# A change to a kernel

A Trainium2 kernel in raw Bass for eight cores. Each change is traced through the code before it is run; then its result is given, and at the end why.

## The inputs

From the reference program:

~~~python
kernel_name = 'mk_sandwich_d1_jaxref_2048_5f0d7f'
def setup_inputs(seed: int = 0):
    np.random.seed(seed)
    _w = jnp.asarray
    def _L0_attn_setup():
        import jax, jax.numpy as jnp
        import numpy as np
        import math
        D = 256
        N = 2048
        B = 8
        N_PLUS_1 = 2048
        key = jax.random.key(seed)
        k1, k2, k3, k4, k5 = jax.random.split(key, 5)
        scale = 1.0 / math.sqrt(D)
        return {'Z_in': jax.random.normal(k1, (B, D + 1, N), dtype=jnp.float32), 'A_l': jax.random.normal(k2, (D, D), dtype=jnp.float32) * scale, 'r_l': jax.random.normal(k3, (1,), dtype=jnp.float32), 'B_l': jax.random.normal(k4, (D, D), dtype=jnp.float32) * scale, 'C_l': jax.random.normal(k5, (D, D), dtype=jnp.float32) * scale}
    _L0_attn_in = _L0_attn_setup()
    def _L0_ffn_setup():
        import jax, jax.numpy as jnp
        import numpy as np
        HIDDEN = 2048
        INTER = 5632
        B, S = (2, 2048)
        def _ternary(key, shape):
            return jax.random.randint(key, shape, -1, 2).astype(jnp.float32)
        key = jax.random.key(seed)
        ks = jax.random.split(key, 7)
        x = jax.random.normal(ks[0], (B, S, HIDDEN), dtype=jnp.float32)
        gate_w = _ternary(ks[1], (INTER, HIDDEN))
        up_w = _ternary(ks[2], (INTER, HIDDEN))
        down_w = _ternary(ks[3], (HIDDEN, INTER))
        gate_s = jax.random.uniform(ks[4], (INTER,), minval=0.01, maxval=0.1, dtype=jnp.float32)
        up_s = jax.random.uniform(ks[5], (INTER,), minval=0.01, maxval=0.1, dtype=jnp.float32)
        down_s = jax.random.uniform(ks[6], (HIDDEN,), minval=0.01, maxval=0.1, dtype=jnp.float32)
        return {'x': x, 'gate_w': gate_w, 'up_w': up_w, 'down_w': down_w, 'gate_s': gate_s, 'up_s': up_s, 'down_s': down_s}
    _L0_ffn_in = _L0_ffn_setup()
    _d = {
        "L0_attn_Z_in": _L0_attn_in["Z_in"],
        "L0_attn_A_l": _L0_attn_in["A_l"],
        "L0_attn_r_l": _L0_attn_in["r_l"],
        "L0_attn_B_l": _L0_attn_in["B_l"],
        "L0_attn_C_l": _L0_attn_in["C_l"],
        "L0_ffn_gate_w": _L0_ffn_in["gate_w"],
        "L0_ffn_up_w": _L0_ffn_in["up_w"],
        "L0_ffn_down_w": _L0_ffn_in["down_w"],
        "L0_ffn_gate_s": _L0_ffn_in["gate_s"],
        "L0_ffn_up_s": _L0_ffn_in["up_s"],
        "L0_ffn_down_s": _L0_ffn_in["down_s"],
    }
    _x0 = _d["L0_attn_Z_in"]
    _d["L0_attn_Z_in"] = jax.random.normal(jax.random.fold_in(jax.random.key(seed), 1), (4, 2048, 2048), dtype=_x0.dtype)
    del _x0
    return _d
~~~

## The kernel

This version passes the check below. Parts that the changes do not touch are left out, as marked.

~~~python
from contextlib import ExitStack
import numpy as np
import ml_dtypes
import concourse.bass as bass
import concourse.mybir as mybir
from concourse.bass_utils import run_bass_kernel_spmd
F32 = mybir.dt.float32
BF16 = mybir.dt.bfloat16
AF = mybir.ActivationFunctionType
ALU = mybir.AluOpType
AX = mybir.AxisListType
P = 128
D = 2048
R = 1024
DT = R // P
NT = D // P
MQ = 512
NQ = D // MQ
J = 256
II = 5632
IT = II // P
HT = D // P
EPS = 1e-5
ORD = [2, 3, 0, 1, 4, 5, 6, 7]
BLKS = [6] * 6 + [8]
BASE = [sum(BLKS[:b]) for b in range(len(BLKS))]
NB = len(BLKS)
WS = 3
HS = 10
NM = IT
# ... lines 31 to 35 left out
PROD = {1: (A11, B11), 2: (A12, B21), 3: (S4, B22), 4: (A22, T4),
        5: (S1, T1), 6: (S2, T2), 7: (S3, T3)}
FULL, HEAD, REST = range(3)
COLS = (slice(0, MQ), slice(0, MQ - P), slice(MQ - P, MQ))
EARLY = 2
C_RL, C_MK, C_OM, C_LM, C_GS, C_US = 0, 1, 9, 17, 18, 62
C_N = 106
def build_nc():
    nc = bass.Bass("TRN2", target_bir_lowering=False,
                   dynamic_dma_scratch_size=4096)
    t_x = nc.dram_tensor("x", [R, D], F32, kind="ExternalInput")
    t_xf = nc.dram_tensor("xcol", [DT - 2, P, NT, P], F32, kind="ExternalInput")
    t_xtop = nc.dram_tensor("xtop", [J, D], F32, kind="ExternalInput")
    t_bc = nc.dram_tensor("bc", [P, 3, 2, J], F32, kind="ExternalInput")
    t_cpk = nc.dram_tensor("cpk", [P, C_N], F32, kind="ExternalInput")
    t_idm = nc.dram_tensor("idm", [P, 2, P], BF16, kind="ExternalInput")
    t_gu = nc.dram_tensor("gu", [NM, P, 4, R], F32, kind="ExternalInput")
    t_dw = nc.dram_tensor("dw", [2, IT, P, 2, MQ], F32, kind="ExternalInput")
    t_ds = nc.dram_tensor("dsr", [P, D], F32, kind="ExternalInput")
    t_y = nc.dram_tensor("y", [R, D], F32, kind="ExternalOutput")
    t_c21 = nc.dram_tensor("c21", [4, P, R], F32, kind="Internal")
    es = ExitStack()
    glob = ExitStack()
    def sb(name, shape, dtype=F32, stack=glob):
        return stack.enter_context(nc.sbuf_tensor(name, shape, dtype))
    cpk = sb("cpks", [P, C_N])
    idm = sb("idms", [P, 2, P], BF16)
    eps_c = sb("eps_c", [P, 1])
# ... lines 64 to 83 left out
    cN = sb("cN", [P, DT])
# ... lines 85 to 91 left out
    wsq = sb("wsq", [P, DT])
    vw = sb("vw", [P, DT])
    lnW = sb("lnW", [P, DT])
    rW = sb("rW", [P, DT])
    bW = sb("bW", [P, DT])
    nmW = sb("nmW", [P, DT])
    wpart = sb("wpart", [P, 2, NQ])
    qpart = sb("qpart", [P, 2, NQ])
    def views(size, *groups):
        out = []
        for group in groups:
            with ExitStack() as s:
                out.append([sb(n, sh, dt, s) for n, sh, dt in group])
        sb(f"hold{nc.sbuf_base}", [P, size // 4])
        return out
# ... lines 107 to 114 left out
     (x1r, junk, _, accl), (_, dwm), (_, wx, tmpe, wse)) = views(
# ... lines 116 to 130 left out
    ((xf, xT, xr), (wr, ws, sg, dwr, dS), (_, dwl), (_, dsB)) = views(
        70656,
        [("xf", [P, 3, NT, P], F32), ("xT", [P, 3, NT, P], BF16),
         ("xr", [P, 4, D], F32)],
        [("wr", [P, WS, 4, R], BF16), ("ws", [P, 2, 2, R], BF16),
         ("sg", [P, 4, MQ], BF16), ("dwr", [P, 2, 6, 2, MQ], BF16),
# ... lines 137 to 141 left out
    ps = psum.enter_context(nc.psum_tensor("ps", [P, 8, MQ], F32))
    GB = (6, 7)
    def t0_bank(k):
        return {5: 2, 6: 1}.get(k, k % 4)
    XT_D = (0, 1, 4, 5, 6, 7)
    def xc_by(i, nt=NT - 1):
        k = XT_D.index(i)
        return 4 * k + nt // 4 + 1
    def lt_by(i):
        return a_lt, 2 * i + 2
    def sem(name):
        return es.enter_context(nc.semaphore(name))
# ... lines 154 to 160 left out
    d_c, d_cl = sem("d_c"), sem("d_cl")
    d_ds, d_xo6, d_xo7 = sem("d_ds"), sem("d_xo6"), sem("d_xo7")
    d_ya = sem("d_ya")
    d_y = [sem(f"d_y{k}") for k in range(4)]
    d_xf = [sem(f"d_xf{s}") for s in range(3)]
    g_own, g_mu, p_mu, v_mb = (sem(n) for n in (
        "g_own", "g_mu", "p_mu", "v_mb"))
# ... lines 168 to 171 left out
    p_p, p_d = sem("p_p"), sem("p_d")
    v_eps, v_idle, v_own, v_mv, v_g, v_nb, v_xn, v_v, v_att = (
        sem(n) for n in ("v_eps", "v_idle", "v_own", "v_mv", "v_g", "v_nb",
                         "v_xn", "v_v", "v_att"))
    v_xt, v_st, v_nmu, v_ss, v_epi, v_va, v_x1, v_vb, v_ng = (
        sem(n) for n in ("v_xt", "v_st", "v_nmu", "v_ss", "v_epi", "v_va",
                         "v_x1", "v_vb", "v_ng"))
    v_ts, v_ws, v_j, v_h, v_a = (sem(n) for n in (
        "v_ts", "v_ws", "v_j", "v_h", "v_a"))
    v_w4, v_dt, v_ds = sem("v_w4"), sem("v_dt"), sem("v_ds")
    v_p, v_sc, v_vw, v_bw, v_st6, v_st7 = (sem(n) for n in (
        "v_p", "v_sc", "v_vw", "v_bw", "v_st6", "v_st7"))
    a_own, a_rx, a_xn, a_v, a_att, a_xt, a_amx, a_cast, a_sd = (
        sem(n) for n in ("a_own", "a_rx", "a_xn", "a_v", "a_att",
                         "a_xt", "a_amx", "a_cast", "a_sd"))
    a_sq1, a_rn, a_sq2, a_r2, a_lnf, a_s, a_c = (sem(n) for n in (
        "a_sq1", "a_rn", "a_sq2", "a_r2", "a_lnf", "a_s", "a_c"))
    a_sqw, a_rw, a_nrm = sem("a_sqw"), sem("a_rw"), sem("a_nrm")
    a_st = sem("a_st")
    ATT_A = [(0, 2, 3, 5, 7), (0, 2, 3, 5, 7), (0, 2, 4, 6), (0, 2, 4, 6)]
    def att_by(n):
        on_a = sum(p in ATT_A[q] for q in range(4) for p in range(8)
                   if 8 * q + p <= n)
        if n % 8 in ATT_A[n // 8]:
            return a_att, on_a
        return v_att, n + 1 - on_a + (n == 31)
    def pair_bank(n):
        q, p = n // 8, n % 8
        return (4, 6, 0)[n % 3 if q < 2 else (p + 1) % 2]
    MIX = [(0, 0), (0, 1), (0, 2), (1, 0), (1, 1), (0, 3), (1, 2), (1, 3)]
    MIX += [(i, q) for i in range(2, DT) for q in range(NQ)]
    MIX_N = {t: k + 1 for k, t in enumerate(MIX)}
# ... lines 204 to 206 left out
    P_EARLY = [(2, 1, FULL), (2, 2, FULL), (0, 1, FULL), (1, 1, FULL),
# ... lines 208 to 211 left out
    P_N = {t: i + 1 for i, t in enumerate(P_EARLY)}
    def pn(m, k, c=FULL):
        if (m, k, c) in P_N:
            return P_N[m, k, c]
        n = len(P_EARLY)
        if k in (1, 2):
            return n + 7 * (m - 3) + {1: 4, 2: 6}[k]
        n += 7 * (m - 2)
        if m == NM - 1:
            return n + {6: 1, 5: 2, 7: 3, 4: 4, 3: 5}[k]
        return n + {6: 1, 5: 2, 7: 3, 4: 5, 3: 7}[k]
    C_EARLY = [(0, 1, FULL), (1, 1, FULL), (0, 6, HEAD), (1, 6, HEAD),
               (2, 1, FULL), (0, 7, HEAD), (1, 7, HEAD), (0, 6, REST),
               (1, 6, REST), (0, 7, REST), (1, 7, REST)]
    C_N_EARLY = {t: i + 1 for i, t in enumerate(C_EARLY)}
    def cn(m, k, c=FULL):
        if (m, k, c) in C_N_EARLY:
            return C_N_EARLY[m, k, c]
        return len(C_EARLY) + 3 * (m - 2) + {1: 0, 6: 1, 7: 2}[k]
    def tmp_of(m, k):
        if m < EARLY or (m, k) == (EARLY, 1):
            return tmpe[:, 3 * m + {1: 0, 6: 1, 7: 2}[k], :]
        return tmp[:, (3 * (m - 2) + {1: 0, 6: 1, 7: 2}[k] - 1) % 4, :]
    J_EARLY = [(0, 2, FULL), (1, 2, FULL), (0, 7, HEAD), (1, 7, HEAD),
               (0, 3, HEAD), (1, 3, HEAD), (0, 7, REST), (1, 7, REST),
               (0, 3, REST), (1, 3, REST), (2, 2, FULL)]
    J_N = {t: i + 1 for i, t in enumerate(J_EARLY)}
    def jn(m, k, c=FULL):
        if (m, k, c) in J_N:
            return J_N[m, k, c]
        n = len(J_EARLY)
        if k == 2:
            return n + 3 * (m - 3) + 2
        n += 3 * (m - 2)
        if m == NM - 1:
            return n + {7: 1, 3: 2}[k]
        return n + {7: 1, 3: 3}[k]
    H_EARLY = [(0, 0, FULL), (1, 1, HEAD), (1, 0, HEAD), (0, 1, HEAD),
               (1, 1, REST), (1, 0, REST), (0, 1, REST)]
    H_N = {t: i + 1 for i, t in enumerate(H_EARLY)}
    def hn(gi, h, c=REST):
        if gi < 2:
            return H_N[gi, h, FULL if (gi, h) == (0, 0) else c]
        return len(H_EARLY) + 4 * (gi // 2 - 1) + {
            (0, 0): 1, (1, 1): 2, (1, 0): 3, (0, 1): 4}[(gi % 2, h)]
    def wn(m, k):
        return 3 * m + k
    TS = (T1, T2, T3, T4)
    def tn(i, t):
        return 4 * (i - 4) + TS.index(t) + 1
    def banks_of(m):
        if m < EARLY:
            return m, 2 + m
        r = 2 * (m - 2)
        return (4, 6, 7)[r % 3], (4, 6, 7)[(r + 1) % 3]
    def bank_2(m):
        return (6, 7)[m] if m < EARLY else 5
    def w_by(m):
        if m == 3:
            return d_wx, 16
        return d_w[m % WS], 16 * (m // WS + (0 if m % WS == 0 and m > 3 else 1))
    def w_of(m):
        return wx[:, :, :] if m == 3 else wr[:, m % WS, :, :]
    LI_H = {2: (0, 0), 7: (1, 1), 4: (1, 0), 3: (0, 1)}
    LAST = DT - 1
    LB = NB - 1
    def blk_of(gi):
        return next(k for k in range(NB) if gi < BASE[k] + BLKS[k])
    def w_at(m, k):
        if k == S4 and m < EARLY:
            return wse[:, m, :]
        if k in (S1, S4):
            return ws[:, m % 2, 0, :]
        if k == S2:
            return ws[:, m % 2, 1, :]
        return w_of(m)[:, k, :]
    def dw_row(gi, hc):
        k = gi - BASE[LB]
        t = dwl[:, k] if k < 6 else dwm[:, k - 6]
        return t[:, hc % 2, hc // 2, :]
    def unit(m):
        b = blk_of(m)
        n = m - BASE[b]
        return None if b == 0 or n > 3 else 4 * (b - 1) + n
    STEPS = ((A11, B11), (A12, B21), (S2, T2), (S1, T1), (S3, T3), (S4, B22),
             (A22, T4))
    UNITS = 4 * LB
    STEP_V = {0: 1, 1: 2, 2: 3, 3: 4, 4: 5, 5: 6}
    def row(tt, lo=0, hi=D):
        if tt < 4:
            t = acch[:, tt, lo:hi]
        elif hi - lo == D:
            return accl[:, :, tt - 4, :]
        else:
            t = accl[:, lo // R, tt - 4, lo % R:lo % R + hi - lo]
        return halves(t) if hi - lo == D else t
    def halves(t):
        return t.rearrange("p (d c) -> p d c", d=2)
    def sync(e):
        def load_x(i):
            dt = ORD[i]
            e.dma_start(xr[:, i % 4, :],
                        t_x.ap()[dt * P:(dt + 1) * P, :]).then_inc(
                            d_xl[i % 4], 16)
        def store_x1(i):
            dt = ORD[i]
            e.wait_ge(v_x1, i + 1)
            e.dma_start(t_y.ap()[dt * P:(dt + 1) * P, :],
                        xr[:, i % 4, :]).then_inc(d_sp[i], 16)
        for k, (lo, hi) in enumerate([(0, R), (R, D)]):
            for jt in range(2):
                e.dma_start(xr[:, 2 + jt, lo:hi],
                            t_xtop.ap()[jt * P:(jt + 1) * P, lo:hi]).then_inc(
                                d_xt[jt][k], 16)
        e.wait_ge(d_xt[0][1], 16)
        load_x(0)
        e.dma_start(idm[:, :, :], t_idm.ap()).then_inc(d_idm, 16)
        e.dma_start(cpk[:, :], t_cpk.ap()).then_inc(d_cpk, 16)
        load_x(1)
        def load_xf(k):
            if k >= 3:
                e.wait_ge(v_xc, xc_by(XT_D[k - 3]))
            e.dma_start(xf[:, k % 3, :, :], t_xf.ap()[k]).then_inc(
                d_xf[k % 3], 16)
        load_xf(0)
        e.dma_start(stg[:, 2, :, :], t_bc.ap()[:, 2]).then_inc(d_amx, 16)
        load_xf(1)
        e.wait_ge(v_xn, 4)
# ... lines 340 to 353 left out
        e.wait_ge(p_p, pn(NM - 3, 3))
        e.dma_start(dsB[:, :], t_ds.ap()).then_inc(d_ds, 16)
        e.wait_ge(p_p, pn(NM - 1, 3))
        e.wait_ge(d_sp[6], 16)
        e.dma_start(x1r[:, 0, :], t_y.ap()[6 * P:7 * P, :]).then_inc(d_xo6, 16)
        e.wait_ge(d_c, 16 * UNITS)
        e.dma_start(accl[:, 0, :, :],
                    t_c21.ap().rearrange("t p c -> p t c")).then_inc(d_cl, 16)
        e.wait_ge(d_sp[7], 16)
        e.dma_start(x1r[:, 1, :], t_y.ap()[7 * P:8 * P, :]).then_inc(d_xo7, 16)
        for k in range(2):
            e.wait_ge(v_st6, k + 1)
            e.dma_start(t_y.ap()[6 * P:7 * P, k * R:(k + 1) * R],
                        row(6, k * R, (k + 1) * R)).then_inc(d_y[k], 16)
        for k in range(4):
            ks = slice(k * MQ, (k + 1) * MQ)
            e.wait_ge(v_st7, k + 1)
            e.dma_start(t_y.ap()[7 * P:8 * P, ks],
                        row(7, k * MQ, (k + 1) * MQ)).then_inc(d_y[k], 16)
        e.wait_ge(d_ya, 96)
        for k in range(4):
            e.wait_ge(d_y[k], 32 if k < 2 else 16)
    def gpsimd(e):
        own = [0]
        def mine(ins):
            own[0] += 1
            ins.then_inc(g_own, 1)
        def settle():
            e.wait_ge(g_own, own[0])
        def split(i):
# ... lines 384 to 394 left out
            settle()
            e.tensor_tensor(lo, mur[:, :], mid, ALU.subtract).then_inc(g_mu, 1)
        def load_w(m):
            e.dma_start(w_of(m), t_gu.ap()[m]).then_inc(w_by(m)[0], 16)
        def next_w(m):
            e.wait_ge(v_w4, m + 1)
            e.wait_ge(p_p, pn(m, 4, REST if m < EARLY else FULL))
            load_w(m + 3)
        def load_dw(b, j, p):
            gi = BASE[b] + 2 * p
            e.dma_start(
                dwr[:, j, 2 * p:2 * p + 2, :, :],
                t_dw.ap()[j, gi:gi + 2].rearrange(
                    "t p d c -> p t d c")).then_inc(d_dw[j], 16)
        def load_row(k):
            dst = dwl[:, k] if k < 6 else dwm[:, k - 6]
            e.dma_start(dst, t_dw.ap()[:, BASE[LB] + k].rearrange(
                "j p d c -> p j d c")).then_inc(d_dl[k // 6], 16)
        e.wait_ge(d_xt[0][0], 16)
        e.dma_start(bcb[:, :, :, :], t_bc.ap()[:, 0:2]).then_inc(d_bc, 16)
        split(0)
        split(1)
# ... lines 417 to 430 left out
        for m in range(2, NM):
# ... lines 432 to 434 left out
            if b:
# ... lines 436 to 444 left out
                elif b < LB and n < 4:
                    e.wait_ge(p_d, 7 * (4 * b - 2))
                    if n == 2:
                        load_dw(b, 0, 0)
# ... lines 449 to 451 left out
                elif b == LB and n < 7:
                    e.wait_ge(p_d, 7 * (4 * b - 2) if n < 4 else 28 * b)
                    for k in {2: (0,), 3: (1,), 4: (), 5: (2, 3, 4),
                              6: (5, 6, 7)}[n]:
# ... lines 456 to 460 left out
            if u is not None:
# ... lines 462 to 467 left out
                else:
                    e.dma_start(dst, stage[:, :, :],
                                accum_op=ALU.add).then_inc(d_c, 16)
        for tt in range(6):
            e.wait_ge(a_nrm, tt + 1)
            e.wait_ge(d_sp[ORD.index(tt)], 16)
            e.dma_start(halves(t_y.ap()[tt * P:(tt + 1) * P, :]), row(tt),
                        accum_op=ALU.add).then_inc(d_ya, 16)
    def tensor(e):
        def idle(n):
            for _ in range(n):
                e.matmul(ps[:, 3, :], att[:, NT - 1, 0:P],
                         att[:, NT - 1, 0:MQ], start=True, stop=True)
# ... lines 481 to 544 left out
        def t0(i, q):
            for nt in range(NT):
                t0_mm(i, q, nt)
# ... lines 548 to 664 left out
        def down_step(u, k):
            b, j, tp = u // 4, u % 4 // 2, u % 2
            first = j == 0 and tp == 0
            if k == 0:
                if first:
                    e.wait_ge(v_h, hn(BASE[b] + 4, 0))
                if tp == 0:
                    e.wait_ge(d_dw[j], 48 * (b + 1))
# ... lines 673 to 677 left out
            elif k == 1:
                if first:
                    e.wait_ge(v_h, hn(BASE[b] + 5, 0))
                if u:
                    e.wait_ge(v_a, 6 * u)
                else:
                    e.wait_ge(v_h, hn(1, 0))
                    e.wait_ge(v_j, jn(1, 3, REST))
            else:
# ... lines 687 to 690 left out
                elif first and k == 4:
                    e.wait_ge(v_ds, 4 * (3 * b + 2) + 4)
                e.wait_ge(v_a, 6 * u + k - 1)
            ka, kb = STEPS[k]
            for z in range(2):
                lo = (2 * tp + z) * P
                for p in range(3):
# ... lines 698 to 711 left out
                    t = e.matmul(
                        ps[:, 2 * (k % 2) + z, :], lhs[:, at:at + P], rhs,
                        start=(k in (0, 1, 3) and p == 0), stop=(p == 2),
                        skip_group_check=True)
            t.then_inc(p_d, 1)
        def down_mm(tt, gi, hc, bk):
            return e.matmul(
                ps[:, bk, :], hdn[:, gi % HS, tt * P:(tt + 1) * P],
                dw_row(gi, hc),
                start=(gi == BASE[LB]), stop=(gi == IT - 1))
        def down_needs(gi, tt):
            e.wait_ge(v_h, hn(gi, tt // 4))
            if tt == 0 and gi == BASE[LB]:
                e.wait_ge(d_dl[0], 96)
            if tt == 0 and gi == IT - 2:
                e.wait_ge(d_dl[1], 32)
# ... lines 728 to 742 left out
        for nt in range(NT):
# ... lines 744 to 746 left out
            if nt == 11:
                v_mm(2, (2, 3))
        def spread(i, q, lo, nt):
            if nt < lo:
                return
            at = -(-(nt - lo) * NT // (NT - lo))
            to = -(-(nt + 1 - lo) * NT // (NT - lo))
            for k in range(at, to):
                t0_mm(i, q, k)
# ... lines 756 to 818 left out
        for m in range(2, NM):
            u = unit(m)
            for k, (mm, kk) in enumerate(((m, 6), (m, 5), (m, 7), (m + 1, 1),
# ... lines 822 to 824 left out
                if u is not None:
                    down_step(u, k)
        e.wait_ge(a_st, UNITS)
        e.wait_ge(v_a, 6 * UNITS)
        for gi in range(BASE[LB], BASE[LB] + 6):
            down_needs(gi, 0)
# ... lines 831 to 834 left out
        for gi in (IT - 2, IT - 1):
            down_needs(gi, 0)
            for hc in range(4):
                t = down_mm(0, gi, hc, hc)
        t.then_inc(p_d, 1)
        for tt in range(1, DT):
            for hc in range(4):
# ... lines 842 to 845 left out
                                (v_j, jn(NM - 1, 3)))[hc])
                elif tt == 2:
                    e.wait_ge(v_a, 6 * UNITS + 1)
                else:
                    e.wait_ge(v_p, 2 * (tt - 3) + hc // 2 + 1)
                for gi in range(BASE[LB], IT):
                    if tt == 4 and hc == 0:
                        down_needs(gi, tt)
                    t = down_mm(tt, gi, hc, bk)
                t.then_inc(p_d, 1)
    def vector(e):
        own = [0]
        def mine(ins):
            own[0] += 1
            ins.then_inc(v_own, 1)
        def settle():
            e.wait_ge(v_own, own[0])
        def chunk(i, c):
            if c == 0:
                e.wait_ge(d_xl[i % 4], 16 * (i // 4 + 1))
                if i > 0:
                    e.wait_ge(v_nmu, i)
            e.bn_stats(bn6[:, c, :],
                       xr[:, i % 4, c * MQ:(c + 1) * MQ]).then_inc(v_st, 1)
        def ends(i):
# ... lines 871 to 880 left out
            if dt < 2:
# ... lines 882 to 888 left out
                e.scalar_tensor_tensor(
                    sS[:, dt:dt + 1], cpk[:, C_MK + dt:C_MK + dt + 1], rl,
                    sS[:, dt:dt + 1], ALU.mult, ALU.add).then_inc(v_ss, 1)
            else:
                if i == 0:
                    e.wait_ge(d_cpk, 16)
                e.tensor_tensor(
                    sS[:, dt:dt + 1], cpk[:, C_MK + dt:C_MK + dt + 1], rl,
                    ALU.mult).then_inc(v_ss, 1)
        def v_out(q, banks):
            e.wait_ge(p_v, 2 * q + 2)
            e.tensor_copy(V[:, 1, q * MQ:(q + 1) * MQ],
                          ps[:, banks[1], :]).then_inc(v_v, 1)
        def att_out(n):
# ... lines 903 to 910 left out
            if n == 31:
                e.wait_ge(v_att, att_by(n)[1] - 1)
                e.tensor_scalar(att[:, NT - 1, D - 1:D], att[:, NT - 1, D - 1:D],
                                cpk[:, C_LM:C_LM + 1], None,
                                ALU.mult).then_inc(v_att, 1)
        def xt_out(i):
            e.wait_ge(p_xt, 2 * i - 2)
            src = ps[:, 6:8, :].rearrange("p b c -> p (b c)")
            e.tensor_copy(xT[:, i % 3, 8:16, :],
                          src.rearrange("p (k c) -> p k c", c=P)).then_inc(
                              v_xt, 1)
        def center(i, quarters=(0, 1, 2, 3)):
# ... lines 923 to 933 left out
            e.tensor_tensor(
                xT[:, i % 3, lo:lo + 4 * n, :],
                xf[:, k % 3, lo:lo + 4 * n, :],
                nmu.unsqueeze(1).broadcast_to([P, 4 * n, P]),
                ALU.add).then_inc(v_xc, n)
        def mean_out(k):
            e.wait_ge(p_mu, k + 1)
            e.tensor_copy(mub[:, k, :], ps[:, 3, 0:P]).then_inc(v_mb, 1)
# ... lines 942 to 955 left out
        def norm_a_sum(i):
            dt = ORD[i]
            c = slice(dt, dt + 1)
            e.wait_ge(v_epi, MIX_N[(i, 3)])
            mine(e.reduce_sum(m1s[:, c], nacc[:, dt, :], AX.X))
            settle()
            mine(e.scalar_tensor_tensor(
                va[:, c], m1s[:, c], -1.0 / (D * D), m1s[:, c],
                ALU.mult, ALU.mult))
        def norm_a_var(i):
            dt = ORD[i]
            c = slice(dt, dt + 1)
            e.wait_ge(a_sq1, SQ1_N[(i, 1)])
            mine(e.reduce_sum(q1s[:, c], sq1[:, dt, :], AX.X))
            settle()
            e.scalar_tensor_tensor(
                va[:, c], q1s[:, c], 1.0 / D, va[:, c],
                ALU.mult, ALU.add).then_inc(v_va, 1)
        def x1(i):
            dt = ORD[i]
            c = slice(dt, dt + 1)
            e.wait_ge(a_rn, i + 1)
            e.scalar_tensor_tensor(
                xr[:, i % 4, :], vp[:, i % 2, :], rN[:, c], xr[:, i % 4, :],
                ALU.mult, ALU.add, accum_out=s2a[:, c]).then_inc(v_x1, 1)
# ... lines 981 to 994 left out
        def norm_b_bias(i):
            dt = ORD[i]
            c = slice(dt, dt + 1)
            e.wait_ge(a_r2, i + 1)
            e.scalar_tensor_tensor(
                ng2[:, c], s2a[:, c], -1.0 / D, r2[:, c],
                ALU.mult, ALU.mult).then_inc(v_ng, 1)
# ... lines 1002 to 1014 left out
        def gated(gi, h, q, src, cols=FULL):
            if gi < HS:
                e.wait_ge(v_x1, min(7 + gi // 4, 8))
            else:
                e.wait_ge(p_d, 28 * (blk_of(gi - HS) + 1))
            e.wait_ge(a_s, hn(gi, h, cols))
            at = COLS[cols]
            e.scalar_tensor_tensor(
                hdn[:, gi % HS, h * MQ + at.start:h * MQ + at.stop], src,
                cpk[:, C_US + gi:C_US + gi + 1], sg[:, q, at],
                ALU.mult, ALU.mult).then_inc(v_h, 1)
# ... lines 1026 to 1043 left out
        def join(m, k, cols=FULL):
            a_bk, b_bk = banks_of(m)
            at = COLS[cols]
            src = {2: 1, 7: 7, 3: 6}[k]
            bk = bank_2(m) if k == 2 else b_bk
            e.wait_ge(p_p, pn(m, 5 if k == 7 else k, cols))
            e.wait_ge(a_c, cn(m, src, cols))
            e.tensor_tensor(tmp_of(m, src)[:, at], tmp_of(m, src)[:, at],
                            ps[:, bk, at], ALU.add).then_inc(v_j, 1)
        def gated_join(m, k, cols=FULL):
            if m % 2:
                li, h = LI_H[k]
                at = COLS[cols]
                e.wait_ge(v_j, jn(m, k, cols))
                gated(2 * (m // 2) + li, h, 2 * li + h,
                      tmp_of(m, {2: 1, 7: 7, 3: 6}[k])[:, at], cols)
        def gated_last(m, cols=FULL):
            e.wait_ge(p_p, pn(m, 4, cols))
            gated(2 * (m // 2) + 1, 0, 2,
                  ps[:, banks_of(m)[0], COLS[cols]], cols)
# ... lines 1064 to 1338 left out
        gated_join(NM - 1, 3)
        def add(tt, lo, hi):
            at = row(tt, lo, hi).rearrange("p (a b) -> p a b", b=MQ)
            e.wait_ge(p_d, 7 * UNITS + 1 + 4 * (tt - 1) + hi // MQ)
            bk = 4 * (tt % 2)
            e.tensor_tensor(at, at, ps[:, bk + lo // MQ:bk + hi // MQ, :],
                            ALU.add).then_inc(v_p, 1)
        def scale(tt, lo, hi):
            at = row(tt, lo, hi)
            n = hi // R if tt < LAST else hi // MQ
            k = n - 1
            e.wait_ge(v_p, 2 * (tt - 1) + n)
            e.scalar_tensor_tensor(
                at, at, 1.0, dsB[:, lo:hi], ALU.mult,
                ALU.mult, accum_out=wpart[:, tt % 2, k:k + 1]).then_inc(v_sc, 1)
        def means(tt):
            c = slice(tt, tt + 1)
            mine(e.tensor_scalar_mul(nmW[:, c], wsum[:, c], -1.0 / D))
            mine(e.scalar_tensor_tensor(
                vw[:, c], wsum[:, c], -1.0 / (D * D), wsum[:, c],
                ALU.mult, ALU.mult))
        def joined(tt):
            n = 4 if tt == LAST else 2
            e.wait_ge(v_sc, 1 + 2 * (tt - 1) + n)
            mine(e.reduce_sum(wsum[:, tt:tt + 1], wpart[:, tt % 2, 0:n], AX.X))
            settle()
            means(tt)
        def variance(tt):
            c = slice(tt, tt + 1)
            settle()
            e.scalar_tensor_tensor(
                vw[:, c], wsq[:, c], 1.0 / D, vw[:, c],
                ALU.mult, ALU.add).then_inc(v_vw, 1)
        def bias(tt):
            c = slice(tt, tt + 1)
            e.wait_ge(a_rw, tt + 1)
            e.scalar_tensor_tensor(
                bW[:, c], nmW[:, c], rW[:, c], cN[:, c],
                ALU.mult, ALU.add).then_inc(v_bw, 1)
        def sum_x1(tt, lo, hi):
            return e.tensor_tensor(
                row(tt, lo, hi), row(tt, lo, hi), x1r[:, tt - 6, lo:hi],
                ALU.add)
        first = acch[:, 0, :].rearrange("p (a b) -> p a b", b=MQ)
        e.wait_ge(p_d, 7 * UNITS + 1)
        e.wait_ge(v_a, 6 * UNITS)
        e.tensor_tensor(first, first, ps[:, 0:4, :], ALU.add).then_inc(v_a, 1)
        e.wait_ge(d_ds, 16)
        e.wait_ge(v_a, 6 * UNITS + 1)
        e.scalar_tensor_tensor(
            acch[:, 0, :], acch[:, 0, :], 1.0, dsB[:, :], ALU.mult, ALU.mult,
            accum_out=wsum[:, 0:1]).then_inc(v_sc, 1)
        e.wait_ge(v_sc, 1)
        means(0)
        for tt in range(1, LAST):
            if tt == 4:
                e.wait_ge(d_cl, 16)
            add(tt, 0, R)
            scale(tt, 0, R)
            e.wait_ge(a_sqw, tt)
            variance(tt - 1)
            add(tt, R, D)
            bias(tt - 1)
            scale(tt, R, D)
            joined(tt)
        for k in range(2):
            add(LAST, k * MQ, (k + 1) * MQ)
            scale(LAST, k * MQ, (k + 1) * MQ)
        e.wait_ge(a_sqw, 7)
        variance(6)
        add(LAST, R, R + MQ)
        scale(LAST, R, R + MQ)
        bias(6)
        add(LAST, R + MQ, D)
        scale(LAST, R + MQ, D)
        joined(LAST)
        e.wait_ge(a_nrm, 7)
        e.wait_ge(d_xo6, 16)
        sum_x1(6, 0, R).then_inc(v_st6, 1)
        e.wait_ge(a_sqw, 11)
        mine(e.reduce_sum(wsq[:, LAST:DT], qpart[:, LAST % 2, :], AX.X))
        variance(LAST)
        bias(LAST)
        e.wait_ge(a_nrm, 8)
        sum_x1(6, R, D).then_inc(v_st6, 1)
        for k in range(4):
            e.wait_ge(a_nrm, 9 + k)
            if k == 0:
                e.wait_ge(d_xo7, 16)
            sum_x1(7, k * MQ, (k + 1) * MQ).then_inc(v_st7, 1)
    def scalar(e):
        own = [0]
        def mine(ins):
            own[0] += 1
            ins.then_inc(a_own, 1)
        def settle():
            e.wait_ge(a_own, own[0])
        def v_out(q, banks):
            e.wait_ge(p_v, 2 * q + 1)
            e.copy(V[:, 0, q * MQ:(q + 1) * MQ],
                   ps[:, banks[0], :]).then_inc(a_v, 1)
        def att_out(n):
            q, p = n // 8, n % 8
            if p not in ATT_A[q]:
                return
            bk = pair_bank(n)
            e.wait_ge(p_s, n + 1)
            e.activation(att[:, 2 * p:2 * p + 2, q * MQ:(q + 1) * MQ],
                         ps[:, bk:bk + 2, :], AF.Relu).then_inc(a_att, 1)
        def cast(i, half):
            dt = ORD[i]
            hs = slice(half * R, (half + 1) * R)
            if half == 0:
                e.wait_ge(v_nmu, i + 1)
                if i == 3:
                    e.wait_ge(p_xt, 2)
            e.activation(pc[:, hs], xr[:, i % 4, hs], AF.Identity,
                         bias=nmu1[:, dt:dt + 1]).then_inc(a_cast, 1)
        def sd(i):
            c = slice(ORD[i], ORD[i] + 1)
            e.wait_ge(v_nmu, i + 1)
            mine(e.activation(lnt1[:, c], mv1[:, ORD[i], 1:2], AF.Ln,
                              bias=eps_c[:, :]))
            settle()
            e.activation(sd1[:, c], lnt1[:, c], AF.Exp,
                         scale=0.5).then_inc(a_sd, 1)
        def xt_out(i):
            e.wait_ge(p_xt, 2 * i - 3)
            src = ps[:, 4:6, :].rearrange("p b c -> p (b c)")
            e.copy(xT[:, i % 3, 0:8, :],
                   src.rearrange("p (k c) -> p k c", c=P)).then_inc(a_xt, 1)
        def lt_out(i, g):
            b = 2 if (i, g) == (6, 0) else 6 if i == LAST else 4 + 2 * g
            dt = ORD[i]
            o = (dt % 4) * P
            c = 2 * (dt // 4) + g
            e.wait_ge(p_lt, 2 * i + g + 1)
            e.copy(bop[:, c, :, o:o + P],
                   ps[:, b:b + 2, :].rearrange(
                       "p b (k c) -> p (b k) c", c=P)).then_inc(a_lt, 1)
        def square1(i, half):
            dt = ORD[i]
            hs = slice(half * R, (half + 1) * R)
            e.wait_ge(v_epi, MIX_N[(i, 2 * half + 1)])
            if i >= 2:
                e.wait_ge(p_lt, 2 * i - 2)
            e.activation(lc[:, i % 2, hs], vp[:, i % 2, hs], AF.Square,
                         accum_out=sq1[:, dt, half:half + 1]).then_inc(
                             a_sq1, 1)
        def norm_a(i):
            c = slice(ORD[i], ORD[i] + 1)
            e.wait_ge(v_va, i + 1)
            mine(e.activation(lnA[:, c], va[:, c], AF.Ln, bias=e1[:, c]))
            settle()
            e.activation(rN[:, c], lnA[:, c], AF.Exp,
                         scale=-0.5).then_inc(a_rn, 1)
        def square2(i):
            c = slice(ORD[i], ORD[i] + 1)
            e.wait_ge(v_x1, i + 1)
            e.wait_ge(a_sq1, SQ1_N[(i, 1)])
            e.activation(lc[:, i % 2, :], xr[:, i % 4, :], AF.Square,
                         accum_out=q2a[:, c]).then_inc(a_sq2, 1)
        def norm_b(i):
            c = slice(ORD[i], ORD[i] + 1)
            e.wait_ge(v_vb, i + 1)
            mine(e.activation(lnB[:, c], vb[:, c], AF.Ln, bias=eps_c[:, :]))
            settle()
            e.activation(r2[:, c], lnB[:, c], AF.Exp,
                         scale=-0.5).then_inc(a_r2, 1)
            e.wait_ge(v_ng, i + 1)
            e.activation(lc[:, i % 2, :], xr[:, i % 4, :], AF.Identity,
                         scale=r2[:, c], bias=ng2[:, c]).then_inc(a_lnf, 1)
        def silu(gi, h, q, src, cols=FULL):
            if gi >= 2:
                e.wait_ge(v_h, hn(gi - 2, h))
            e.activation(sg[:, q, COLS[cols]], src, AF.Silu,
                         scale=cpk[:, C_GS + gi:C_GS + gi + 1]).then_inc(a_s, 1)
        def take(m, k, cols=FULL):
            at = COLS[cols]
            e.wait_ge(p_p, pn(m, k, cols))
            if cn(m, k) > len(C_EARLY) + 4:
                n = 3 * (m - 2) + {1: 0, 6: 1, 7: 2}[k] - 4
                m0, k0 = 2 + n // 3, (2, 3, 7)[n % 3]
                li, h = LI_H[k0]
                gi = 2 * (m0 // 2) + li
                e.wait_ge(v_h if m0 % 2 else a_s, hn(gi, h))
            e.copy(tmp_of(m, k)[:, at],
                   ps[:, banks_of(m)[0], at]).then_inc(a_c, 1)
        def joined(m, k, cols=FULL):
            if m % 2 == 0:
                li, h = LI_H[k]
                e.wait_ge(v_j, jn(m, k, cols))
                silu(2 * (m // 2) + li, h, 2 * li + h,
                     tmp_of(m, {2: 1, 7: 7, 3: 6}[k])[:, COLS[cols]], cols)
        def silu_last(m, cols=FULL):
            e.wait_ge(p_p, pn(m, 4, cols))
            silu(2 * (m // 2) + 1, 0, 2,
                 ps[:, banks_of(m)[0], COLS[cols]], cols)
# ... lines 1537 to 1544 left out
        for q in range(NQ):
            qs = slice(q * MQ, (q + 1) * MQ)
            e.activation(Xn[:, 1, qs], xr[:, 3, qs], AF.Identity,
                         scale=rx[:, 1:2], bias=nbx[:, :]).then_inc(a_xn, 1)
            if q == 1:
                v_out(0, (0, 1))
# ... lines 1551 to 1554 left out
        for p in range(8):
# ... lines 1556 to 1558 left out
            elif p == 6:
                e.wait_ge(d_amx, 16)
                e.copy(amixb[:, :, :], stg[:, 2, :, :]).then_inc(a_amx, 1)
        for p in range(8):
            att_out(16 + p)
# ... lines 1564 to 1625 left out
        for m in range(2, NM):
# ... lines 1627 to 1636 left out
            if u is not None:
                e.wait_ge(p_d, 7 * u + 7)
                if u:
                    e.wait_ge(d_c, 16 * u)
                e.copy(stage[:, :, :], ps[:, 0:2, :]).then_inc(a_st, 1)
        def squares(tt, k):
            ks = slice(0, D) if k is None else slice(k * MQ, (k + 1) * MQ)
            s = wsq[:, tt:tt + 1] if k is None else qpart[:, tt % 2, k:k + 1]
            e.wait_ge(v_sc, 1 + 2 * tt if k is None else 2 * tt + k)
            if tt:
                e.wait_ge(a_sqw, tt + (k or 0))
            e.activation(halves(junk[:, :]) if k is None else junk[:, ks],
                         row(tt, ks.start, ks.stop), AF.Square,
                         accum_out=s).then_inc(a_sqw, 1)
        def rstd(tt):
            c = slice(tt, tt + 1)
            e.wait_ge(v_vw, tt + 1)
            mine(e.activation(lnW[:, c], vw[:, c], AF.Ln, bias=eps_c[:, :]))
            settle()
            e.activation(rW[:, c], lnW[:, c], AF.Exp,
                         scale=-0.5).then_inc(a_rw, 1)
        def normed(tt, k):
            c = slice(tt, tt + 1)
            ks = slice(0, D) if k is None else slice(k * MQ, (k + 1) * MQ)
            e.wait_ge(v_bw, tt + 1)
            e.activation(row(tt, ks.start, ks.stop),
                         row(tt, ks.start, ks.stop), AF.Identity,
                         scale=rW[:, c], bias=bW[:, c]).then_inc(a_nrm, 1)
        squares(0, None)
        for tt in range(1, LAST):
            rstd(tt - 1)
            normed(tt - 1, None)
            squares(tt, None)
        def normed_half(k):
            c = slice(6, 7)
            at = row(6, k * R, (k + 1) * R)
            e.wait_ge(v_bw, 7)
            e.activation(at, at, AF.Identity, scale=rW[:, c],
                         bias=bW[:, c]).then_inc(a_nrm, 1)
        squares(LAST, 0)
        squares(LAST, 1)
        rstd(6)
        squares(LAST, 2)
        normed_half(0)
        squares(LAST, 3)
        normed_half(1)
        rstd(LAST)
        for k in range(4):
            normed(LAST, k)
    with nc.Block() as blk:
        blk.sync(sync)
        blk.gpsimd(gpsimd)
# ... lines 1689 to 1695 left out
def kernel(L0_attn_Z_in, L0_attn_A_l, L0_attn_r_l, L0_attn_B_l, L0_attn_C_l,
# ... lines 1697 to 1699 left out
    Z = np.asarray(L0_attn_Z_in, dtype=f32)
# ... lines 1701 to 1710 left out
    def pack_w(w):
        return w.T.reshape(HT, P, IT, P).transpose(2, 1, 0, 3).reshape(
            IT, P, D)
    def two(m):
        return m.reshape(2, P, J).transpose(1, 0, 2)
# ... lines 1716 to 1758 left out
~~~

## The check

Each version is built for the chip and then run in the instruction-level simulator with its race detector on. The run must end, and the outputs must be finite and agree with the reference within bounds. A version can fail by a data race, a semaphore race, a deadlock, NaN or inf, wrong values, a read of memory that it has not written, or a refusal by the build. The simulator fills memory that was never written with NaN and refuses most reads of bytes that still belong to an earlier tile.

## Change 1, to the kernel above

~~~diff
--- before.py
+++ after.py
@@ -97,6 +97,8 @@
     nmW = sb("nmW", [P, DT])
     wpart = sb("wpart", [P, 2, NQ])
     qpart = sb("qpart", [P, 2, NQ])
+    qsum = sb("qsum", [P, 1])
+    qeps = sb("qeps", [P, 2])
     def views(size, *groups):
         out = []
         for group in groups:
@@ -161,7 +163,7 @@
     d_c, d_cl = sem("d_c"), sem("d_cl")
     d_ds, d_xo6, d_xo7 = sem("d_ds"), sem("d_xo6"), sem("d_xo7")
     d_ya = sem("d_ya")
-    d_y = [sem(f"d_y{k}") for k in range(4)]
+    d_y = sem("d_y")
     d_xf = [sem(f"d_xf{s}") for s in range(3)]
     g_own, g_mu, p_mu, v_mb = (sem(n) for n in (
         "g_own", "g_mu", "p_mu", "v_mb"))
@@ -179,14 +181,16 @@
     v_ts, v_ws, v_j, v_h, v_a = (sem(n) for n in (
         "v_ts", "v_ws", "v_j", "v_h", "v_a"))
     v_w4, v_dt, v_ds = sem("v_w4"), sem("v_dt"), sem("v_ds")
-    v_p, v_sc, v_vw, v_bw, v_st6, v_st7 = (sem(n) for n in (
-        "v_p", "v_sc", "v_vw", "v_bw", "v_st6", "v_st7"))
+    v_p, v_sc, v_vw, v_n6, v_n7, v_fin = (sem(n) for n in (
+        "v_p", "v_sc", "v_vw", "v_n6", "v_n7", "v_fin"))
     a_own, a_rx, a_xn, a_v, a_att, a_xt, a_amx, a_cast, a_sd = (
         sem(n) for n in ("a_own", "a_rx", "a_xn", "a_v", "a_att",
                          "a_xt", "a_amx", "a_cast", "a_sd"))
     a_sq1, a_rn, a_sq2, a_r2, a_lnf, a_s, a_c = (sem(n) for n in (
         "a_sq1", "a_rn", "a_sq2", "a_r2", "a_lnf", "a_s", "a_c"))
-    a_sqw, a_rw, a_nrm = sem("a_sqw"), sem("a_rw"), sem("a_nrm")
+    a_sqw, a_rw, a_bw, a_nrm = (sem(n) for n in (
+        "a_sqw", "a_rw", "a_bw", "a_nrm"))
+    a_seed = sem("a_seed")
     a_st = sem("a_st")
     ATT_A = [(0, 2, 3, 5, 7), (0, 2, 3, 5, 7), (0, 2, 4, 6), (0, 2, 4, 6)]
     def att_by(n):
@@ -274,6 +278,9 @@
         return wx[:, :, :] if m == 3 else wr[:, m % WS, :, :]
     LI_H = {2: (0, 0), 7: (1, 1), 4: (1, 0), 3: (0, 1)}
     LAST = DT - 1
+    PIECES = ((0, R), (R, 3 * MQ), (3 * MQ, D))
+    FINAL = ((6, 0, R), (6, R, D), (LAST, 3 * MQ, D), (LAST, 0, MQ), (LAST, MQ, R),
+             (LAST, R, 3 * MQ))
     LB = NB - 1
     def blk_of(gi):
         return next(k for k in range(NB) if gi < BASE[k] + BLKS[k])
@@ -361,18 +368,12 @@
                     t_c21.ap().rearrange("t p c -> p t c")).then_inc(d_cl, 16)
         e.wait_ge(d_sp[7], 16)
         e.dma_start(x1r[:, 1, :], t_y.ap()[7 * P:8 * P, :]).then_inc(d_xo7, 16)
-        for k in range(2):
-            e.wait_ge(v_st6, k + 1)
-            e.dma_start(t_y.ap()[6 * P:7 * P, k * R:(k + 1) * R],
-                        row(6, k * R, (k + 1) * R)).then_inc(d_y[k], 16)
-        for k in range(4):
-            ks = slice(k * MQ, (k + 1) * MQ)
-            e.wait_ge(v_st7, k + 1)
-            e.dma_start(t_y.ap()[7 * P:8 * P, ks],
-                        row(7, k * MQ, (k + 1) * MQ)).then_inc(d_y[k], 16)
+        for n, (tt, lo, hi) in enumerate(FINAL):
+            e.wait_ge(v_fin, n + 1)
+            e.dma_start(t_y.ap()[tt * P:(tt + 1) * P, lo:hi],
+                        row(tt, lo, hi)).then_inc(d_y, 16)
         e.wait_ge(d_ya, 96)
-        for k in range(4):
-            e.wait_ge(d_y[k], 32 if k < 2 else 16)
+        e.wait_ge(d_y, 16 * len(FINAL))
     def gpsimd(e):
         own = [0]
         def mine(ins):
@@ -718,7 +719,9 @@
             return e.matmul(
                 ps[:, bk, :], hdn[:, gi % HS, tt * P:(tt + 1) * P],
                 dw_row(gi, hc),
-                start=(gi == BASE[LB]), stop=(gi == IT - 1))
+                start=(gi == BASE[LB] and not (tt == LAST and hc > 1)),
+                stop=(gi == IT - 1),
+                skip_group_check=(tt == LAST and hc > 1))
         def down_needs(gi, tt):
             e.wait_ge(v_h, hn(gi, tt // 4))
             if tt == 0 and gi == BASE[LB]:
@@ -846,6 +849,8 @@
                                 (v_j, jn(NM - 1, 3)))[hc])
                 elif tt == 2:
                     e.wait_ge(v_a, 6 * UNITS + 1)
+                elif tt == LAST and hc > 1:
+                    e.wait_ge(a_seed, hc - 1)
                 else:
                     e.wait_ge(v_p, 2 * (tt - 3) + hc // 2 + 1)
                 for gi in range(BASE[LB], IT):
@@ -1345,12 +1350,18 @@
                             ALU.add).then_inc(v_p, 1)
         def scale(tt, lo, hi):
             at = row(tt, lo, hi)
-            n = hi // R if tt < LAST else hi // MQ
-            k = n - 1
-            e.wait_ge(v_p, 2 * (tt - 1) + n)
+            k = hi // R - 1
+            e.wait_ge(v_p, 2 * (tt - 1) + k + 1)
             e.scalar_tensor_tensor(
                 at, at, 1.0, dsB[:, lo:hi], ALU.mult,
                 ALU.mult, accum_out=wpart[:, tt % 2, k:k + 1]).then_inc(v_sc, 1)
+        def scale_seeded(k):
+            lo, hi = PIECES[k]
+            e.wait_ge(p_d, 7 * UNITS + 1 + 4 * (LAST - 1) + hi // MQ)
+            e.scalar_tensor_tensor(
+                row(LAST, lo, hi), ps[:, 4 + lo // MQ, :], 1.0, dsB[:, lo:hi],
+                ALU.mult, ALU.mult,
+                accum_out=wpart[:, LAST % 2, k:k + 1]).then_inc(v_sc, 1)
         def means(tt):
             c = slice(tt, tt + 1)
             mine(e.tensor_scalar_mul(nmW[:, c], wsum[:, c], -1.0 / D))
@@ -1358,27 +1369,39 @@
                 vw[:, c], wsum[:, c], -1.0 / (D * D), wsum[:, c],
                 ALU.mult, ALU.mult))
         def joined(tt):
-            n = 4 if tt == LAST else 2
+            n = 3 if tt == LAST else 2
             e.wait_ge(v_sc, 1 + 2 * (tt - 1) + n)
             mine(e.reduce_sum(wsum[:, tt:tt + 1], wpart[:, tt % 2, 0:n], AX.X))
             settle()
             means(tt)
-        def variance(tt):
+        def known_squares(tt):
+            j = tt % 2
+            part = qpart[:, j, 0:1]
+            if tt == LAST:
+                e.wait_ge(a_sqw, 2 * tt + 2)
+                mine(e.tensor_tensor(qsum[:, :], part, qpart[:, j, 1:2],
+                                     ALU.add))
+                settle()
+                part = qsum[:, :]
+            else:
+                e.wait_ge(a_sqw, 2 * tt)
+            mine(e.tensor_scalar(qeps[:, j:j + 1], part, 1.0 / D, EPS,
+                                 ALU.mult, ALU.add))
+        def offset(tt):
             c = slice(tt, tt + 1)
             settle()
-            e.scalar_tensor_tensor(
-                vw[:, c], wsq[:, c], 1.0 / D, vw[:, c],
-                ALU.mult, ALU.add).then_inc(v_vw, 1)
-        def bias(tt):
+            e.tensor_tensor(vw[:, c], vw[:, c], qeps[:, tt % 2:tt % 2 + 1],
+                            ALU.add).then_inc(v_vw, 1)
+        def normed(tt, lo, hi, done):
             c = slice(tt, tt + 1)
-            e.wait_ge(a_rw, tt + 1)
-            e.scalar_tensor_tensor(
-                bW[:, c], nmW[:, c], rW[:, c], cN[:, c],
-                ALU.mult, ALU.add).then_inc(v_bw, 1)
+            at = row(tt, lo, hi)
+            e.wait_ge(a_bw, tt + 1)
+            e.tensor_scalar(at, at, rW[:, c], bW[:, c],
+                            ALU.mult, ALU.add).then_inc(done, 1)
         def sum_x1(tt, lo, hi):
-            return e.tensor_tensor(
-                row(tt, lo, hi), row(tt, lo, hi), x1r[:, tt - 6, lo:hi],
-                ALU.add)
+            at = row(tt, lo, hi)
+            e.tensor_tensor(at, at, x1r[:, tt - 6, lo:hi], ALU.add).then_inc(
+                v_fin, 1)
         first = acch[:, 0, :].rearrange("p (a b) -> p a b", b=MQ)
         e.wait_ge(p_d, 7 * UNITS + 1)
         e.wait_ge(v_a, 6 * UNITS)
@@ -1390,42 +1413,38 @@
             accum_out=wsum[:, 0:1]).then_inc(v_sc, 1)
         e.wait_ge(v_sc, 1)
         means(0)
+        settle()
+        e.tensor_scalar(vw[:, 0:1], vw[:, 0:1], EPS, None, ALU.add).then_inc(
+            v_vw, 1)
         for tt in range(1, LAST):
             if tt == 4:
                 e.wait_ge(d_cl, 16)
-            add(tt, 0, R)
-            scale(tt, 0, R)
-            e.wait_ge(a_sqw, tt)
-            variance(tt - 1)
-            add(tt, R, D)
-            bias(tt - 1)
-            scale(tt, R, D)
+            for lo, hi in ((0, R), (R, D)):
+                add(tt, lo, hi)
+                scale(tt, lo, hi)
+            known_squares(tt)
             joined(tt)
-        for k in range(2):
-            add(LAST, k * MQ, (k + 1) * MQ)
-            scale(LAST, k * MQ, (k + 1) * MQ)
-        e.wait_ge(a_sqw, 7)
-        variance(6)
-        add(LAST, R, R + MQ)
-        scale(LAST, R, R + MQ)
-        bias(6)
-        add(LAST, R + MQ, D)
-        scale(LAST, R + MQ, D)
+            offset(tt)
+        add(LAST, 0, R)
+        scale(LAST, 0, R)
+        scale_seeded(1)
+        e.wait_ge(d_xo6, 16)
+        e.wait_ge(a_nrm, 7)
+        sum_x1(6, 0, R)
+        scale_seeded(2)
         joined(LAST)
-        e.wait_ge(a_nrm, 7)
-        e.wait_ge(d_xo6, 16)
-        sum_x1(6, 0, R).then_inc(v_st6, 1)
-        e.wait_ge(a_sqw, 11)
-        mine(e.reduce_sum(wsq[:, LAST:DT], qpart[:, LAST % 2, :], AX.X))
-        variance(LAST)
-        bias(LAST)
-        e.wait_ge(a_nrm, 8)
-        sum_x1(6, R, D).then_inc(v_st6, 1)
-        for k in range(4):
-            e.wait_ge(a_nrm, 9 + k)
-            if k == 0:
-                e.wait_ge(d_xo7, 16)
-            sum_x1(7, k * MQ, (k + 1) * MQ).then_inc(v_st7, 1)
+        known_squares(LAST)
+        offset(LAST)
+        normed(6, R, D, v_n6)
+        e.wait_ge(v_n6, 1)
+        sum_x1(6, R, D)
+        normed(LAST, 3 * MQ, D, v_n7)
+        e.wait_ge(d_xo7, 16)
+        e.wait_ge(v_n7, 1)
+        sum_x1(LAST, 3 * MQ, D)
+        for k in range(3):
+            e.wait_ge(a_nrm, 8 + k)
+            sum_x1(LAST, k * MQ, (k + 1) * MQ)
     def scalar(e):
         own = [0]
         def mine(ins):
@@ -1640,49 +1659,60 @@
                     e.wait_ge(d_c, 16 * u)
                 e.copy(stage[:, :, :], ps[:, 0:2, :]).then_inc(a_st, 1)
         def squares(tt, k):
-            ks = slice(0, D) if k is None else slice(k * MQ, (k + 1) * MQ)
-            s = wsq[:, tt:tt + 1] if k is None else qpart[:, tt % 2, k:k + 1]
-            e.wait_ge(v_sc, 1 + 2 * tt if k is None else 2 * tt + k)
-            if tt:
-                e.wait_ge(a_sqw, tt + (k or 0))
-            e.activation(halves(junk[:, :]) if k is None else junk[:, ks],
-                         row(tt, ks.start, ks.stop), AF.Square,
-                         accum_out=s).then_inc(a_sqw, 1)
+            lo, hi = PIECES[k] if tt == LAST else (k * R, (k + 1) * R)
+            e.wait_ge(v_sc, 2 * tt + k)
+            e.wait_ge(a_sqw, 2 * tt + k - 1)
+            e.activation(junk[:, lo:hi], row(tt, lo, hi), AF.Square,
+                         accum_out=qpart[:, tt % 2, k:k + 1]).then_inc(
+                             a_sqw, 1)
         def rstd(tt):
             c = slice(tt, tt + 1)
+            part = wsq[:, 0:1]
+            if tt:
+                n = 2 if tt == LAST else 1
+                part = qpart[:, tt % 2, n:n + 1]
+            e.wait_ge(a_sqw, 17 if tt == LAST else 2 * tt + 1)
             e.wait_ge(v_vw, tt + 1)
-            mine(e.activation(lnW[:, c], vw[:, c], AF.Ln, bias=eps_c[:, :]))
+            mine(e.activation(lnW[:, c], part, AF.Ln, scale=1.0 / D,
+                              bias=vw[:, c]))
             settle()
             e.activation(rW[:, c], lnW[:, c], AF.Exp,
                          scale=-0.5).then_inc(a_rw, 1)
-        def normed(tt, k):
+            e.wait_ge(a_rw, tt + 1)
+            e.activation(bW[:, c], nmW[:, c], AF.Identity, scale=rW[:, c],
+                         bias=cN[:, c]).then_inc(a_bw, 1)
+        def normed(tt, lo, hi):
             c = slice(tt, tt + 1)
-            ks = slice(0, D) if k is None else slice(k * MQ, (k + 1) * MQ)
-            e.wait_ge(v_bw, tt + 1)
-            e.activation(row(tt, ks.start, ks.stop),
-                         row(tt, ks.start, ks.stop), AF.Identity,
-                         scale=rW[:, c], bias=bW[:, c]).then_inc(a_nrm, 1)
-        squares(0, None)
-        for tt in range(1, LAST):
-            rstd(tt - 1)
-            normed(tt - 1, None)
-            squares(tt, None)
-        def normed_half(k):
-            c = slice(6, 7)
-            at = row(6, k * R, (k + 1) * R)
-            e.wait_ge(v_bw, 7)
+            at = row(tt, lo, hi)
+            e.wait_ge(a_bw, tt + 1)
             e.activation(at, at, AF.Identity, scale=rW[:, c],
                          bias=bW[:, c]).then_inc(a_nrm, 1)
-        squares(LAST, 0)
-        squares(LAST, 1)
+        def seed(k):
+            e.wait_ge(v_a, 6 * UNITS)
+            e.wait_ge(v_p, 10)
+            e.copy(ps[:, 4 + k, :],
+                   row(LAST, k * MQ, (k + 1) * MQ)).then_inc(a_seed, 1)
+        e.wait_ge(v_sc, 1)
+        e.activation(halves(junk[:, :]), row(0), AF.Square,
+                     accum_out=wsq[:, 0:1]).then_inc(a_sqw, 1)
+        rstd(0)
+        normed(0, 0, D)
+        for tt in range(1, 6):
+            squares(tt, 0)
+            squares(tt, 1)
+            rstd(tt)
+            normed(tt, 0, D)
+        squares(6, 0)
+        seed(2)
+        seed(3)
+        squares(6, 1)
         rstd(6)
-        squares(LAST, 2)
-        normed_half(0)
-        squares(LAST, 3)
-        normed_half(1)
+        normed(6, 0, R)
+        for k in range(3):
+            squares(LAST, k)
         rstd(LAST)
-        for k in range(4):
-            normed(LAST, k)
+        for k in range(3):
+            normed(LAST, k * MQ, (k + 1) * MQ)
     with nc.Block() as blk:
         blk.sync(sync)
         blk.gpsimd(gpsimd)
~~~

### Trace

1. The hunks in order.
- SBUF: new `qsum` [P,1] and `qeps` [P,2], 12 bytes per partition.
- `d_y` becomes one semaphore. `v_bw`, `v_st6` and `v_st7` go. `v_n6`, `v_n7`, `v_fin`, `a_bw` and `a_seed` arrive.
- New tables `PIECES` (3 pieces of row 7) and `FINAL` (6 stores).
- sync: stores follow `v_fin`, and the end waits on `d_y`.
- tensor: row 7, hc 2 and 3 use start=False and wait for `a_seed`.
- vector: `scale` simplified. New `scale_seeded`, `known_squares`, `offset` and `normed`; `variance` and `bias` removed. The tail is reordered.
- scalar: `squares` in pieces, and `rstd` takes Ln with `scale=1.0 / D, bias=vw[:, c]` and also makes `bW`. `seed` writes PSUM banks 6 and 7. The closing sequence is new.

2. Seeded banks. Does start=False add to the seed or overwrite it? `add` places row 5 at `bk = 4 * (tt % 2)` = 4, so hc 2 and 3 use banks 6 and 7. Row 5's group opened with start=True and wrote 512 columns on 128 partitions. By the Trainium skill's PSUM page, those bits stay set and a ScalarE write leaves them alone. Row 7 at gi=BASE[LB]=36 therefore adds onto the seed. The seed is nonzero, and the page warns that such a seed is lost where an earlier `first_mm` left a bit clear; here every column was written after that clear. The copy is fp32, a legal PSUM write. This closes.

3. Seed ordering. `seed` waits `v_p` >= 10. `add` runs twice for each of rows 1..5, so 10 means row 5's read of banks 6 and 7 is complete. The PE meanwhile is on row 6 (banks 0-3) or row 7 hc 0, 1 (banks 4, 5), or, during `seed(3)`, possibly on row 7 hc 2 (bank 6). Row 7 hc 2 waits `a_seed` >= 1 and hc 3 waits >= 2. The source is `row(7, 1024, 2048)` = `accl[:, 1, 3, :]`; the c21 load writes only `accl[:, 0]`, and the unit sums are covered by `v_a` >= 6*UNITS. No conflict.

4. `scale_seeded`. With UNITS=24, k=1 waits p_d >= 168+1+24+3 = 196, which is row 7 hc 2, and reads bank 6. k=2 waits 197 and reads bank 7. There is one PSUM tensor input and one SBUF input, which is legal. It overwrites `row(7, ...)`, which `seed` read; the PE waited for `a_seed` before the matmul whose p_d is awaited, so that is ordered. The accumulator slots are `wpart[:, 1, 1]` and `[:, 1, 2]`, inside NQ=4.

5. `v_sc` and `v_p` counts. Row 0 gives v_sc 1. Row tt gives 2tt and 2tt+1, so row 1 gives 2, 3 and row 6 gives 12, 13. Row 7 gives 14, 15, 16. `joined(7)` waits 1+12+3 = 16, which is reachable. `scale(7,0,R)` waits v_p >= 13, and `add(7,0,R)` is the thirteenth. These agree.

6. Buffer reuse with period two. Can `squares(3, 0)` overwrite `qpart[:, 1, 0]` before VectorE reads it? `rstd(1)` waits `v_vw` >= 2, which follows `known_squares(1)` through `settle()`, and ScalarE reaches `squares(3,0)` later. `qeps[:, 1]` is rewritten by `known_squares(3)` after a_sqw >= 6, which ScalarE reaches only after that same `v_vw` wait for `offset(1)`. `qpart[:, 1, 1]` is read by the Ln of `rstd(1)`, which is settled. These are ordered.

7. `a_sqw`, run by hand. The row 0 Square gives 1. `squares(1,0)` waits 2+0-1 = 1 and gives 2; `squares(1,1)` waits 2 and gives 3. Row 3 gives 6, 7. Row 5 gives 10, 11. `squares(6,0)` waits 11 and gives 12; `squares(6,1)` gives 13. `for k in range(3): squares(LAST, k)` waits 13, 14, 15 and gives 14, 15, 16. The total is 1 + 12 + 3 = 16.

8. The waiters on it. `known_squares(tt)` below LAST waits 2tt, the first piece. `known_squares(7)` waits 2*7+2 = 16, reachable though later than its two pieces (15) need. `rstd(tt)` waits 2tt+1, both pieces. For the last row the line is `e.wait_ge(a_sqw, 17 if tt == LAST else 2 * tt + 1)`, so 17 is asked where 16 is the final value.

9. Could another increment supply the seventeenth? In the passing code, `squares(tt, None)` waited `a_sqw` >= tt, seven whole rows gave 7 and four pieces gave 11, and VectorE waited exactly 7 and 11. `squares(1, None)` waiting 1 after a single Square is consistent with a start from zero and no hidden increments. The changed code has only the two increment sites, the row 0 activation and `squares`. The omitted regions were present in that passing count. So 17 never arrives.

10. Following it on. ScalarE halts in `rstd(LAST)` before Ln, so `a_rw` stays 7 and `a_bw` stays 7. VectorE finishes `offset(LAST)`, `normed(6, R, D)` (a_bw >= 7) and `sum_x1(6, R, D)`, giving v_fin 2. Then `normed(LAST, 3 * MQ, D, v_n7)` waits `a_bw` >= 8 for ever. sync stores two pieces and waits `v_fin` >= 3 for ever.

11. Does anything stop earlier? At `seed`, ScalarE needs v_p 10, already implied by v_sc 12. `rstd(6)` needs v_vw 7: row 0 gives 1 and rows 1..6 give six more. `sum_x1(6,0,R)` waits a_nrm 7: six full rows plus `normed(6,0,R)`. No earlier cycle appears.

12. Remaining places. `FINAL` matches the `sum_x1` order: 6 low, 6 high, 7 at 1536, then 7 at 0, 512, 1024. `d_y` is awaited only at its full 96, so sharing it is harmless. `normed(6, R, D)` on VectorE writes after `squares(6,1)`, through a_bw 7 behind a_sqw 13, and `v_n6` orders the following add. `bW` is made on ScalarE after a_rw; its `nmW` is settled before v_vw. The writer of `cN` is in omitted lines, so nothing is claimed there.

13. Weighing. The seeding looks riskiest but is closed by `v_p` 10, `a_seed` and the set bits. The certain fault is the threshold 17 against a final count of 16, met on every schedule. No printed access races before it. The forecast is a hang in row 7's `rstd`.

Verdict before the run: it deadlocks (chance of passing: 3 in 100).

### Result

The version deadlocked.

~~~text
DeadlockException: Deadlock detected!
simulate(): machine quiescent with 5 timeline(s) still parked — deadlock:
  Core 0: ACT is stuck at I-1538 (EventSemaphore, just before kernel.py:1676): a_sqw (Sem200) is 16 and must be >= 17. Everything found on this core that adds to it has run; ACT I-1537 (Activation, kernel.py:1665) is the last in program order.
  Core 0: SP is stuck at I-110 (EventSemaphore, just before kernel.py:373): v_fin (Sem183) is 2 and must be >= 3. DVE I-3966 (TensorTensor, kernel.py:1403) would add 1, but comes 4 instructions after I-3962, where DVE is stuck; 3 more instructions would add to it.
  Core 0: DVE is stuck at I-3962 (EventSemaphore, just before kernel.py:1399): a_bw (Sem202) is 7 and must be >= 8. ACT I-1544 (Activation, kernel.py:1682) would add 1, but comes 6 instructions after I-1538, where ACT is stuck.
  Core 0: PL is stuck at I-9775 (EventSemaphore, just after kernel.py:475): barrier_Pool_Activation_PE_DVE_SP_gather (Sem96) is 1 and must be >= 4. ACT I-9766 (Drain, just after kernel.py:1688) would add 1, but comes 14 instructions after I-1538, where ACT is stuck; 2 more instructions would add to it.
  Core 0: PE is stuck at I-9769 (EventSemaphore, just after kernel.py:719): barrier_Pool_Activation_PE_DVE_SP_release (Sem97) is 0 and must be >= 1. PL I-9776 (EventSemaphore) would add 4, but comes 1 instruction after I-9775, where PL is stuck.
~~~

## Trying a fix

Steps 7 to 9 of the trace already found this fault: ACT parks on a_sqw at 16, wanting 17, the literal that the change wrote in rstd for LAST. The row 0 Square and fifteen pieces give 16, and 2 * tt + 2 equals 16 there. SP and DVE are parked only behind a_bw 8.

~~~diff
--- before.py
+++ after.py
@@ -1672,5 +1672,5 @@
                 n = 2 if tt == LAST else 1
                 part = qpart[:, tt % 2, n:n + 1]
-            e.wait_ge(a_sqw, 17 if tt == LAST else 2 * tt + 1)
+            e.wait_ge(a_sqw, 2 * tt + (2 if tt == LAST else 1))
             e.wait_ge(v_vw, tt + 1)
             mine(e.activation(lnW[:, c], part, AF.Ln, scale=1.0 / D,
~~~

Row 7's rstd now waits for 16, the count after its third piece, so Ln still reads a finished qpart. a_rw and a_bw reach 8, then a_nrm 10 and v_fin 6, and d_y reaches 96. Rows 0 to 6 keep their thresholds. The risk is a race or wrong value in the tail that the hang hid, such as the seeded banks or the shared d_y; the counts and orderings recounted there hold. Chance of passing: 88 in 100.

The patched version passed the check.

The run confirms that a threshold of 16 is met and that the hang hid no fault the check can see; the patched version was not run on a chip. The patch cures the fault and gives up nothing of the change. `known_squares` still waits for `2 * tt + 2`, which is 16 for row 7, though it reads only the first two pieces, complete at 15. With 15 there, `rstd` would still order the third piece.

## Why change 1 failed

The rule comes from the code: a wait for at least a count is met only if the increments that can still run reach it. Before the change, the waits of VectorE for 7 and 11 on `a_sqw` were counts that the Squares reached; the change split the rows anew and wrote a literal for the last one. A chip would hang too: the Trainium skill's page on debugging hangs names an unsatisfiable semaphore wait as a cause of a hang. The chip case was not run.

The trace in hindsight. Step 8 decided it by setting the threshold against the final count. Step 9 ruled out another source of `a_sqw` from the passing code, and step 10 gave the counts at which the engines park. The failing run settles step 9's inference about left-out lines, since everything found that adds to `a_sqw` had run, and step 11's claim that nothing stops earlier. In step 2, the bank numbers of the matmuls lean on `add`, because the PE's `bk` is in left-out lines. The patched version keeps the seeding and passes in the simulator. Step 8 also noticed that `known_squares(7)` waits for more than its two pieces need, which is surplus order and no fault. Step 12 rightly claimed nothing about the writer of `cN`.

To carry over. When a change alters how often a counting semaphore is raised or what its waiters ask for, as by splitting a row's work into pieces, add up every increment to its final value and compare it with each waiter, above all with a literal threshold for the last row.
